# A change to a kernel

A Trainium2 kernel in raw Bass. Each change is traced through the code before it is run; then its result is given, and at the end why.

## The inputs

From the reference program:

~~~python
kernel_name = 'mk_prb_d1_jaxref_r4_5739b7'
~~~

The reference program's inputs, by name, type and shape:

~~~text
L0_attn_x: float32 [2, 4096, 256]
L0_attn_W_qkv: float32 [256, 768]
L0_attn_b_qkv: float32 [768]
L0_ffn_W_exp: float32 [256, 1024]
L0_ffn_b_exp: float32 [1024]
L0_ffn_up_weights: float32 [10, 512, 2, 2]
L0_ffn_up_bias: float32 [1024]
L0_ffn_down_weights: float32 [10, 512, 2, 2]
L0_ffn_W_con: float32 [1024, 256]
L0_ffn_b_con: float32 [256]
L0_ffn_down_bias: float32 [256]
~~~

## The kernel

This version passes the check below. Parts that the changes do not touch are left out, as marked.

~~~python
from contextlib import ExitStack
from itertools import accumulate
import concourse.bass as bass
from concourse import mybir
F32 = mybir.dt.float32
BF16 = mybir.dt.bfloat16
F32R = mybir.dt.float32r
F16 = mybir.dt.float16
I32 = mybir.dt.int32
ALU = mybir.AluOpType
ACT = mybir.ActivationFunctionType
AX_X = mybir.AxisListType.X
P = 128
# ... lines 14 to 21 stand in the diff
        self.engine, self.sem, self.done = engine, sem, done
    def __call__(self, instruction):
        self.done = self.done + 1
        instruction.then_inc(self.sem, 1)
        self.engine.wait_ge(self.sem, self.done)
def attention_and_butterfly_ffn(nc, x, w_qkv, b_qk_columns, b_v, w_exp, b_exp, up_planes, up_bias_columns, down_planes,
                                w_con_t, b_con, down_bias, out):
    B, N, D = x.shape
    HD = D // HEADS
    KD = D // P
    TILES = B * N // P
    CT = BANK // P
    CHUNKS = TILES // CT
    HID = w_exp.shape[1]
    HT = HID // P
    STAGES = up_planes.shape[0]
    PAIRS = HID // 2
    QB = 2048
    SUPER = B * N * HEADS // QB
    QG = QB // BANK
    QT = QB // P
    KT = N // P
# ... lines 44 to 49 stand in the diff
    UNITS = KT // 2
    EXPS = QG * KT
    PIECES = N // BANK
    TILES_ALL = SUPER * QT
    UNITS_ALL = SUPER * UNITS
    TURN_TILE = 1
    AHEAD = QT + 3
    COLUMNS = PIECES - 1
    PAIRS_OF_TILE = PIECES // 2
# ... lines 59 to 66 stand in the diff
    v_dram = nc.dram_tensor("v_columns", [CHUNKS, P, CT, D], F32, kind="Internal").ap()
    xnt_dram = nc.dram_tensor("xn_transposed", [P, KD, B * N], F32, kind="Internal").ap()
    x_tiles = x.rearrange("b (t p) d -> p (b t) d", p=P)
    out_tiles = out.rearrange("b (t p) d -> p (b t) d", p=P)
    with ExitStack() as ctx:
        before_ffn = ctx.enter_context(ExitStack())
        def sb(name, shape, dt=F32, until=ctx):
            return until.enter_context(nc.sbuf_tensor(name, shape, dt))
        def sem(name):
            return ctx.enter_context(nc.semaphore(name))
# ... lines 77 to 94 stand in the diff
        def row(vector, n=P):
            return vector.rearrange("(a d) -> a d", a=1).to_broadcast([n, vector.shape[0]])
        k_minus = sb("k_minus", [P, 2, BANK], F16, until=prepare)
        wqkv_high = sb("wqkv_high", [P, KD, 3 * D], F32R, until=prepare)
        wqkv_low = sb("wqkv_low", [P, KD, 3 * D], F32R, until=prepare)
        xt_high = sb("xt_high", [P, 2 * KD, BANK], F32R, until=prepare)
        xt_low = sb("xt_low", [P, 2 * KD, BANK], F32R, until=prepare)
# ... lines 102 to 116 left out
        k_kept = sb("k_kept", [P, KD, BANK], until=prepare)
        diff_parts = sb("diff_parts", [P, KD * PARTS, BANK], F16, until=prepare)
        ones_sq = sb("ones_sq", [P, P], until=prepare)
        heads_of = sb("heads_of", [P, P // HD], until=prepare)
        bias_sq = sb("bias_sq", [P, 2 * KD, P // HD], until=prepare)
        lengths = sb("lengths", [P, 2 * HEADS], until=prepare)
        powers = sb("powers", [P, 2 * HEADS], until=prepare)
# ... lines 124 to 138 stand in the diff
            for half in halves:
# ... lines 140 to 146 stand in the diff
        ps_xt, ps_qk, ps_v = psum[:, 0:2, :], psum[:, 2:6, :], psum[:, 6:8, :]
        s_w = sem("weights_loaded")
        s_minus = sem("minus_k_made")
        s_ident = sem("ident_made")
# ... lines 151 to 159 left out
        s_scaled = sem("w_qk_and_b_qk_scaled")
# ... lines 161 to 177 left out
        s_v = sem("v_done")
        s_parts_out = [sem(f"parts_stored{n}") for n in range(2 * KD)]
# ... lines 180 to 188 stand in the diff
        def chunk_loop(step):
            for c in range(CHUNKS):
                step(c, c // 2, c % 2, min(c, 2), CHUNKS - c)
        IN_ROW = CHUNKS // B
        DIFF_FROM, DIFF_TO = IN_ROW - 2, IN_ROW - 1
        with nc.Block() as block:
# ... lines 195 to 207 stand in the diff
                                        base=0, pattern=[[-HD, P // HD]], channel_multiplier=1).then_inc(s_ident, 1)
                pool.wait_ge(s_ident, 9)
                nc.gpsimd.affine_select(out=heads_of[:, :], in_=heads_of[:, :], compare_op=ALU.is_ge, fill=0.0,
                                        base=HD - 1, pattern=[[HD, P // HD]], channel_multiplier=-1).then_inc(s_ident, 1)
                pool.wait_ge(s_ident, IDENT)
# ... lines 213 to 221 left out
            def _(sp):
# ... lines 223 to 232 left out
                def step(c, i, p, before, left):
# ... lines 234 to 240 left out
                    for m in range(2 * KD):
                        sp.wait_ge(s_parts, 2 * KD * c + m + 1)
                        rows = bass.ds(D * b + P * (m % KD), P)
                        dst = (q_dram if m < KD else k_dram)[:, rows, bass.ds(BANK * of_row, BANK)]
                        sp.dma_start(dst.rearrange("n r k -> r n k"), parts[:, PARTS * m:PARTS * m + PARTS, :])\
                          .then_inc(s_parts_out[m], 16)
                    if of_row == DIFF_TO:
                        for k in range(KD):
                            sp.wait_ge(s_diff_low, KD * b + k + 1)
                            rows = bass.ds(D * b + P * k, P)
# ... lines 251 to 264 left out
            def _(act):
# ... lines 266 to 270 left out
                def normalise(c, p):
# ... lines 272 to 274 left out
                    for t in range(CT):
                        nc.scalar.activation(xn[:, CT * p + t, :], x_tile(c, t), ACT.Identity, bias=nbias[:, p, t:t + 1],
                                             scale=rstd[:, p, t:t + 1]).then_inc(s_xn, 1)
# ... lines 278 to 291 left out
                nc.scalar.activation(powers[:, :], lengths[:, :], ACT.Sqrt, scale=2.0).then_inc(s_root, 1)
                act.wait_ge(s_scaled, 1)
# ... lines 294 to 296 left out
                def step(c, i, p, before, left):
                    for m in range(2 * KD):
# ... lines 299 to 301 left out
                        if c == 0 and m == 0:
                            act.wait_ge(s_scaled, 2)
# ... lines 304 to 308 left out
                        deviation(c + 2, p)
                        normalise(c + 2, p)
# ... lines 311 to 317 stand in the diff
                    if of_row == DIFF_TO:
                        for k in range(KD):
# ... lines 320 to 325 left out
            def _(dve):
# ... lines 327 to 338 left out
                def scale_mean(c, p):
# ... lines 340 to 344 left out
                    nc.vector.scalar_tensor_tensor(nbias[:, p, :], mv[:, CT * p:CT * p + CT, 0], -1.0, rstd[:, p, :],
                                                   ALU.mult, ALU.mult).then_inc(s_nbias, 1)
# ... lines 347 to 357 left out
                dve.wait_ge(s_ident, IDENT)
                nc.vector.scalar_tensor_tensor(squares, wqkv[:, :, 0:2 * D], float(D), wqkv[:, :, 0:2 * D], ALU.mult, ALU.mult)\
                  .then_inc(s_squares, 1)
                scaled = Chain(dve, s_scales)
                scaled(nc.vector.tensor_tensor(bias_scale[:, :], bqk[:, :], bqk[:, :], ALU.mult))
                nc.vector.tensor_tensor(bias_sq[:, :, :], bias_scale[:, :].unsqueeze(2).to_broadcast([P, 2 * KD, P // HD]),
                                        heads_of[:, :].unsqueeze(1).to_broadcast([P, 2 * KD, P // HD]), ALU.mult)\
                  .then_inc(s_squares, 1)
                dve.wait_ge(s_lengths_ps, 2)
                scaled(nc.vector.tensor_reduce(lengths[:, :], ps_lengths.rearrange("p (h d) -> p h d", d=HD), axis=AX_X, op=ALU.add))
                scaled(nc.vector.scalar_tensor_tensor(lengths[:, :], lengths[:, :], 1e-30, ps_bias, ALU.add, ALU.add))
# ... lines 369 to 376 stand in the diff
                    scaled(nc.vector.tensor_tensor(w, w, scale_of, ALU.mult))
                nc.vector.tensor_tensor(own_scale[:, :, :], scales[:, :].rearrange("p (m j) -> p m j", m=2 * KD),
                                        heads_of[:, :].unsqueeze(1).to_broadcast([P, 2 * KD, P // HD]), ALU.mult)\
                  .then_inc(s_scaled, 1)
# ... lines 381 to 388 stand in the diff
                      .then_inc(s_wq, 1)
                low_turned(0, 0)
                bv_pair = bv[:, :].unsqueeze(1).to_broadcast([P, 2, D])
# ... lines 392 to 396 left out
                def step(c, i, p, before, left):
# ... lines 398 to 406 left out
                    for m in range(KD, 2 * KD):
                        k = m - KD
                        if of_row == DIFF_FROM:
                            dve.wait_ge(s_high, 2 * KD * c + m + 1)
                            nc.vector.tensor_copy(k_kept[:, k, :], ps_qk[:, m, :]).then_inc(s_kept, 1)
# ... lines 412 to 432 left out
            def _(pe):
                def transposes(c, p, first=False):
# ... lines 435 to 438 left out
                    for k in range(KD):
                        for t in range(CT):
                            last = nc.tensor.transpose(ps_xt[:, k, P * t:P * t + P],
# ... lines 442 to 446 left out
                for k in range(KD):
                    last = nc.tensor.matmul(ps_lengths, ones_sq[:, :], squares[:, k, :], start=(k == 0), stop=(k == KD - 1))
# ... lines 449 to 452 left out
                def step(c, i, p, before, left):
# ... lines 454 to 458 left out
                    for m in range(2 * KD):
                        if m == KD and left > 1:
                            transposes(c + 1, 1 - p)
                        for n, (w, x, k) in enumerate(passes):
                            last = nc.tensor.matmul(ps_qk[:, m, :], w[:, k, P * m:P * m + P], x[:, KD * p + k, :],
                                                    start=(n == 0), stop=(n == len(passes) - 1))
                        last.then_inc(s_qk_ps, 1)
                    if before:
                        pe.wait_ge(s_v, 2 * c)
                    for t in range(CT):
                        for n, (w, x, k) in enumerate(passes):
                            last = nc.tensor.matmul(ps_v[:, t // 2, (t % 2) * D:(t % 2) * D + D],
                                                    x[:, KD * p + k, P * t:P * t + P],
                                                    w[:, k, 2 * D:3 * D], start=(n == 0), stop=(n == len(passes) - 1))
                        if t % 2:
                            last.then_inc(s_v_ps, 1)
                chunk_loop(step)
        prepare.close()
# ... lines 477 to 489 stand in the diff
        fold = sb("fold", [P, 3, PAIRS], until=before_ffn)
        merged = sb("merged", [P, BANK], BF16, until=before_ffn)
        before_ffn.close()
        gelus = sb("gelus", [P, 2, BANK])
        hidden_high = sb("hidden_high", [P, HT, BANK], F32R)
        hidden_low = sb("hidden_low", [P, HT, BANK], F32R)
# ... lines 496 to 499 left out
        ps_s = psum[:, 0:4, :]
        ps_max = psum[:, 4:7, :]
        ps_o = psum[:, 7, :]
        PIECE = [(1, 0), (1, 1), (0, 0), (1, 2), (0, 1), (0, 2), (1, 3), (0, 3)]
        DIFFERENCE, MERGED = 3, 6
        SCORE = [(r // 2 % 2, 2 * (r // 4) + r % 2) for r in range(2 * QG)]
        LAST_OF_HALF = [max(r for r in range(2 * QG) if SCORE[r][0] == h) for h in range(2)]
        use_of, by_vector, by_scalar, bank_of, use_before, last_in = {}, [], [], [], [], {}
        def use(what, vector):
# ... lines 509 to 522 left out
        for n in range(PAIRED, TILES_ALL + TURN_TILE + 1):
            if n % QT == TURN_TILE:
                use(("neg", n // QT - 1), True)
            for j in range(PIECES if n < TILES_ALL else 0):
                if j != DIFFERENCE:
                    use((n, j), True)
                elif n + 1 < TILES_ALL:
                    use((n + 1, j), False)
        vector_uses, scalar_uses = list(accumulate(by_vector)), list(accumulate(by_scalar))
        def region(n):
# ... lines 533 to 538 stand in the diff
        s_vc = [sem(f"v_cols_loaded{n}") for n in range(2)]
        s_set = sem("constants_set")
        s_region = sem("region_multiplied")
# ... lines 542 to 544 left out
        s_fin = sem("maxima_finished")
        s_neg_in = sem("neg_rows_in_place")
        s_score = sem("scores_multiplied")
        s_exp = sem("exps_done")
# ... lines 549 to 551 left out
        s_evac = sem("sums_added")
# ... lines 553 to 559 left out
        s_wt = sem("w_down_split")
        s_wu_high = sem("w_up_high_parts")
# ... lines 562 to 569 stand in the diff
        s_xp = sem("xn_split")
        s_xnt2 = [sem(f"xn_transposed_loaded{n}") for n in range(2)]
# ... lines 572 to 582 left out
                for p in range(2):
                    step(2 * i + p, i, p, False)
# ... lines 585 to 591 stand in the diff
            for p in range(2):
                engine.wait_ge(s_v_out[p], 16 * CHUNKS // 2)
                engine.wait_ge(s_xt_out[p], 16 * CHUNKS // 2)
# ... lines 595 to 605 stand in the diff
                pool.dma_start(w_up[0:1, 2, :], row(b_exp, 1)).then_inc(s_wld, 16)
                pool.dma_start(w_down_t[:, :, :], w_con_t.rearrange("(k p) n -> p k n", p=P)).then_inc(s_wld, 16)
# ... lines 608 to 610 left out
                mult, add = ALU.mult, ALU.add
                def load_planes(n):
                    _, _, src, s = turns[n]
                    flat = src[s].rearrange("a b k -> (a b k)")
                    pool.dma_start(planes[:, n % 2, :, :].rearrange("p a k -> p (a k)"), row(flat)).then_inc(s_plane[n % 2], 16)
                def fold_weights(k):
# ... lines 617 to 619 left out
                    pair = w[:, :, :].rearrange("p r (n two s) -> p r n two s", two=2, s=stride)
# ... lines 621 to 626 left out
                    if k % 6 == 0:
# ... lines 628 to 633 left out
                        nc.gpsimd.tensor_tensor(tmp(0), a, plane(0, 0), mult).then_inc(s_fold, 1)
                        chain.done += 1
                    if k % 6 == 1:
                        nc.gpsimd.tensor_tensor(tmp(1), b, plane(0, 1), mult).then_inc(s_fold, 1)
# ... lines 638 to 646 left out
                def scale_and_add(s):
                    pool.wait_ge(s_recip, s + 1)
                    dims = o_t[:, :, 0:HD]
                    chain(nc.gpsimd.tensor_tensor(dims, dims, recip[:, :].unsqueeze(2).to_broadcast([P, QT, HD]), ALU.mult))
                    dst = y[:, s:s + 1, :].rearrange("p o (t d) -> p (o t) d", d=HD)
# ... lines 652 to 657 stand in the diff
                pool.wait_ge(s_evac, SUPER)
            @block.sync
            def _(sp):
                def load_v(n, slot):
                    b, head = divmod(n, HEADS)
                    for c in range(IN_ROW):
                        src = v_dram[IN_ROW * b + c, :, :, HD * head:HD * head + HD]
                        at = KT * slot + CT * c
                        sp.dma_start(v_cols[:, at:at + CT, 0:HD], src).then_inc(s_vc[slot], 16)
# ... lines 667 to 682 stand in the diff
                    head, more = s // 2 + 1, s + 2 < SUPER
# ... lines 684 to 691 stand in the diff
                        load_v(head, head % 2)
                    if s + 1 < SUPER:
                        place_neg(s + 1)
# ... lines 695 to 703 stand in the diff
                    sp.dma_start(xnt2[:, KD * p:KD * p + KD, :], xnt_dram[:, :, bass.ds(BANK * c, BANK)]).then_inc(s_xnt2[p], 16)
# ... lines 705 to 722 left out
            @block.scalar
# ... lines 724 to 735 stand in the diff
                    if nth >= QG:
                        act.wait_ge(s_region_free, vector_uses[use_of[(nth - QG) // PAIRS_OF_TILE, "second",
                                                                      (nth - QG) % PAIRS_OF_TILE]])
                    nc.scalar.activation(probs[:, 1, BANK * (nth % QG):BANK * (nth % QG) + BANK],
                                         region(use_of[n, "apart", i]), ACT.Relu).then_inc(s_spilled, 1)
                def rectify(n):
                    act.wait_ge(s_diff_ps, spilled(n))
                    if n >= PAIRED + 2:
                        act.wait_ge(s_region_free, vector_uses[use_of[n - 2, MERGED]])
                    nc.scalar.activation(spill[:, n % 2, :], region(use_of[n, DIFFERENCE]), ACT.Relu).then_inc(s_spilled, 1)
# ... lines 746 to 750 left out
                act.wait_ge(s_ones_in, 16 * 4)
                act.wait_ge(s_region_free, vector_uses[use_of[PAIRED - 1, "second", PAIRS_OF_TILE - 1]])
# ... lines 753 to 780 left out
            def _(dve):
                def reduce_piece(n, j):
                    use = use_of[n, j]
                    column = COLUMNS * (n % QT) + j - (j > DIFFERENCE)
                    largest = maxima[:, n // QT % 2, column:column + 1]
                    if j == MERGED:
                        dve.wait_ge(s_spilled, spilled(n))
                        dve.wait_ge(s_region, vector_uses[use])
                        nc.vector.tensor_tensor_reduce(merged[:, :], region(use), spill[:, n % 2, :], 1.0, LOWEST,
                                                       ALU.add, ALU.max, accum_out=largest).then_inc(s_region_free, 1)
                    else:
                        dve.wait_ge(s_region, vector_uses[use])
                        nc.vector.tensor_reduce(largest, region(use), axis=AX_X, op=ALU.max).then_inc(s_region_free, 1)
                def reduce_pair(n, i):
                    use, nth = use_of[n, "second", i], PAIRS_OF_TILE * n + i
                    column = COLUMNS * (n % QT) + i
                    dve.wait_ge(s_spilled, nth + 1)
                    dve.wait_ge(s_region, vector_uses[use])
                    at = 2 * BANK + BANK // 2 * (nth % QG)
                    largest_of_pair = probs[:, 0, at:at + BANK // 2].bitcast(BF16)
                    nc.vector.tensor_tensor_reduce(largest_of_pair, region(use), probs[:, 1, BANK * (nth % QG):BANK * (nth % QG) + BANK],
                                                   1.0, LOWEST, ALU.add, ALU.max,
                                                   accum_out=maxima[:, n // QT % 2, column:column + 1]).then_inc(s_region_free, 1)
                def negate(m):
                    dve.wait_ge(s_region_free, vector_uses[use_of[(QT - 1, "second", PAIRS_OF_TILE - 1) if m == 0 else
# ... lines 806 to 824 stand in the diff
                    if s > 0:
                        dve.wait_ge(s_evac, s)
                    nc.vector.transpose(o_t[:, :, :].rearrange("p t v -> p (t v)"), ps_o).then_inc(s_o_free, 1)
                def invert(s):
                    dve.wait_ge(s_o_free, s + 1)
                    nc.vector.reciprocal(recip[:, :], o_t[:, :, HD]).then_inc(s_recip, 1)
                def split_w_up(k):
# ... lines 832 to 837 stand in the diff
                                            ALU.subtract).then_inc(s_wu, 1)
                def split_w_down(m):
                    dve.wait_ge(s_wt_ps, m + 1)
                    nc.vector.tensor_copy(w_down_high[:, m, :], turned_weights(m)).then_inc(s_wt_high, 1)
                    dve.wait_ge(s_wt_high, m + 1)
                    nc.vector.tensor_tensor(w_down_low[:, m, :], turned_weights(m), w_down_high[:, m, :].bitcast(F32),
                                            ALU.subtract).then_inc(s_wt, 1)
                def add_bias():
                    dve.wait_ge(s_bup, 16)
                    dve.wait_ge(s_bias_ps, 1)
                    nc.vector.tensor_tensor(bias_up[:, 1, :], bias_up[:, 0, :], psum[:, 4, 0:HT], ALU.add).then_inc(s_bias, 1)
                def split_xn(c, i, p):
                    slot = slice(KD * p, KD * p + KD)
                    dve.wait_ge(s_xnt2[p], 16 * (i + 1))
                    nc.vector.tensor_copy(xn_high[:, slot, :], xnt2[:, slot, :]).then_inc(s_xp_high, 1)
# ... lines 853 to 887 left out
                def step(c, i, p, left):
                    for m in range(HT):
                        dve.wait_ge(s_h_high, HT * c + m + 1)
# ... lines 891 to 896 left out
                    nc.vector.tensor_tensor(tiles, ps_d[:, :, 0:D], tiles, ALU.add).then_inc(s_d, 1)
                dve.wait_ge(s_evac, SUPER)
# ... lines 899 to 904 left out
            def _(pe):
                def free_region(use):
                    before = use_before[use]
# ... lines 908 to 911 left out
                def pairs(n, i):
# ... lines 913 to 919 stand in the diff
                            rows = slice(lower, lower + ROWS)
# ... lines 921 to 927 stand in the diff
                            elif keys is k_minus:
                                last.then_inc(s_diff_ps, 1)
                def piece(n, j):
                    if j == DIFFERENCE:
                        n += 1
                    if n >= TILES_ALL:
# ... lines 934 to 966 stand in the diff
                    head = s // 2
                    if at == 0 and half == 0:
                        if s > 0:
                            pe.wait_ge(s_o_free, s)
# ... lines 971 to 977 stand in the diff
                pe.wait_ge(s_k[0], 16 * K_LOADS)
# ... lines 979 to 982 left out
                def turn_weights(m):
                    if m == 0:
                        pe.wait_ge(s_evac, SUPER - 2)
                        pe.wait_ge(s_region_free, vector_uses[use_of["neg", SUPER - 1]])
                    if m >= 3:
                        pe.wait_ge(s_wt, m - 2)
                    for k in range(KD):
                        last = nc.tensor.transpose(turned_weights(m)[:, P * k:P * k + P], w_down_t[:, k, P * m:P * m + P], ident[:, :])
                    last.then_inc(s_wt_ps, 1)
                def turn_bias():
                    pe.wait_ge(s_wt, HT)
                    for n in range(HT):
                        last = nc.tensor.matmul(psum[:, 4, n:n + 1], w_up[0:1, 2, P * n:P * n + P], one[0:1, 0:1],
                                                start=True, stop=True)
                    last.then_inc(s_bias_ps, 1)
                piece(PAIRED - 1, DIFFERENCE)
                for n in range(PAIRED, AHEAD):
# ... lines 1000 to 1003 left out
                    if n == AHEAD - 2:
                        pe.wait_ge(s_ones_in, 16 * 4)
                        pe.wait_ge(s_region_free, PAIRS_OF_TILE * PAIRED)
                        pe.wait_ge(s_spilled, PAIRS_OF_TILE * PAIRED)
                        for r in range(QG):
# ... lines 1009 to 1015 stand in the diff
                        neg_to_rows(n // QT - 1)
# ... lines 1017 to 1040 left out
                def up(c, i, p, first):
                    pe.wait_ge(s_xp, c + 1)
                    for m in range(HT):
# ... lines 1044 to 1049 left out
                        for n, (w, x, k) in enumerate(passes):
                            last = nc.tensor.matmul(ps_h[:, m % 4, :], w[:, k, P * m:P * m + P], x[:, KD * p + k, :],
                                                    start=(n == 0), stop=(n == len(passes) - 1))
                        last.then_inc(s_h_ps, 1)
                def down(c, p, first):
# ... lines 1055 to 1059 left out
                    for m in range(HT):
                        pe.wait_ge(s_h_low, HT * c + m + 1)
                        for t in range(CT):
                            for n, (h, w) in enumerate(((hidden_high, w_down_high), (hidden_low, w_down_high),
                                                        (hidden_high, w_down_low))):
                                last = nc.tensor.matmul(ps_d[:, t, 0:D], h[:, m, P * t:P * t + P], w[:, m, :],
# ... lines 1066 to 1080 left out
    D = L0_attn_x.shape[-1]
    data = {
        "x": np.asarray(L0_attn_x), "w_qkv": np.asarray(L0_attn_W_qkv), "b_qk_columns": columns(L0_attn_b_qkv[:2 * D]),
        "b_v": np.asarray(L0_attn_b_qkv[2 * D:]),
        "w_exp": np.asarray(L0_ffn_W_exp), "b_exp": np.asarray(L0_ffn_b_exp),
        "up_planes": planes(L0_ffn_up_weights), "up_bias_columns": columns(L0_ffn_up_bias),
        "down_planes": planes(L0_ffn_down_weights),
# ... lines 1088 to 1101 left out
~~~

## The check

Each version is built for the chip and then run in the instruction-level simulator with its race detector on. The run must end, and the outputs must be finite and agree with the reference within bounds. A version can fail by a data race, a semaphore race, a deadlock, NaN or inf, wrong values, a read of memory that it has not written, or a refusal by the build. The simulator fills memory that was never written with NaN and refuses most reads of bytes that still belong to an earlier tile.

## Change 1, to the kernel above

~~~diff
--- before.py
+++ after.py
@@ -14,8 +14,7 @@
 BANK = 512
 EPS = 1e-5
 HEADS = 16
-BOUND_LOG = 15
-SHIFT_UNIT = 2.0 ** BOUND_LOG
+BOUND = 2.0 ** 15
 EXPONENT_BITS = 0x7F800000
 class Chain:
     def __init__(self, engine, sem, done=0):
@@ -44,6 +43,7 @@
     PARTS = 2
     ROWS = 3 * HD
     VW = 32
+    SUMMED = HD + 1
     MAX_PARTS = 2
     HALF_N = N // 2
     HALF_P = P // 2
@@ -59,8 +59,8 @@
     PAIRED = QT + TURN_TILE
     WEIGHT_OPS = 36
     LOWEST = -3.4e38
-    BEFORE_PLANES = (BANK // 2 + 4 * QB + 2 * QT * COLUMNS + 2 * KT * VW + QB // 2 + HALF_N // 2 + BANK // 2 + QT * VW + QT
-                     + MAX_PARTS * QT // 2 + P // 2 + QT + 2 * BANK) - (2 * BANK + 2 * HT * BANK)
+    BEFORE_PLANES = (BANK // 2 + 4 * QB + 2 * QT * COLUMNS + 2 * KT * VW + QB + HALF_N + BANK // 2 + QT * VW + QT
+                     + MAX_PARTS * QT // 2 + P + QT + 2 * BANK) - (2 * BANK + 2 * HT * BANK)
     q_dram = nc.dram_tensor("q_parts", [PARTS, B * D, N], F16, kind="Internal").ap()
     k_dram = nc.dram_tensor("k_parts", [PARTS, B * D, N], F16, kind="Internal").ap()
     diff_dram = nc.dram_tensor("k_difference_parts", [PARTS, B * D, BANK], F16, kind="Internal").ap()
@@ -77,18 +77,17 @@
         psum = ctx.enter_context(nc.psum_tensor("psum", [P, 8, BANK], F32))
         y = sb("y", [P, TILES, D])
         ident = sb("ident", [P, P])
-        ident_half = sb("ident_half", [P, P], F16)
+        ident_bf = sb("ident_bf", [P, P], BF16)
         one = sb("one", [1, 2])
         warm = sb("warm", [1, 2])
         w_up = sb("w_up", [P, 3, HID])
         w_down_t = sb("w_down_t", [P, KD, HID])
-        rows_a = sb("q_rows0_1", [P, 2, QB], F16)
-        rows_b = sb("q_rows2_k_rows0", [P, 2, QB], F16)
-        q_rows = [rows_a[:, 0, :], rows_a[:, 1, :], rows_b[:, 0, :]]
-        k_rows = [rows_b[:, 1, :]]
-        w_up_low = sb("w_up_low", [P, KD, HID], F32R)
-        w_down_low = sb("w_down_low", [P, HT, D], F32R)
-        exp_scale = sb("exp_scale", [P, HEADS])
+        q_halves = sb("q_halves", [P, 2, QB], F16)
+        k_halves = sb("k_halves", [P, 2, HALF_N], F16)
+        q_rows = [sb("q_rows0", [P, QB], F32R)]
+        k_rows = [sb("k_rows0", [P, HALF_N], F32R)]
+        unscales = sb("unscales", [P, 2 * HEADS])
+        max_scale = sb("max_scale", [P, HEADS])
         bias_up = sb("bias_up", [P, 2, HT])
         k_diff = [sb("k_diff0", [P, BANK], F16, until=before_ffn)]
         prepare = ctx.enter_context(ExitStack())
@@ -124,15 +123,15 @@
         scales = sb("scales", [P, 2 * HEADS], until=prepare)
         own_scale = sb("own_scale", [P, 2 * KD, P // HD], until=prepare)
         bias_scale = sb("bias_scale", [P, 2 * KD], until=prepare)
-        s_q = [sem(f"q_rows_loaded{n}") for n in range(4)]
-        s_k = [sem(f"k_rows_loaded{n}") for n in range(2)]
+        s_q = [sem(f"q_halves_loaded{n}") for n in range(2)]
+        s_k = [sem(f"k_halves_loaded{n}") for n in range(2)]
         LOADS, K_LOADS = 6, 9
         def load_q(sp, head, half, slot, halves=(0, 1)):
             rows = bass.ds(HD * head, HD)
             for lower in (HALF_P * n for n in halves):
                 for first, part in enumerate((0, 0, 1)):
                     src = q_dram[part, rows, QB * half:QB * half + QB]
-                    dst = q_rows[slot][lower + HD * first:lower + HD * first + HD, :]
+                    dst = q_halves[lower + HD * first:lower + HD * first + HD, slot, :]
                     sp.dma_start(dst, src).then_inc(s_q[slot], 16)
         def load_k(sp, head, slot, halves=(0, 1), difference=True):
             rows = bass.ds(HD * head, HD)
@@ -140,7 +139,7 @@
                 for first, part in enumerate((0, 1, 0)):
                     src = k_dram[part, rows, HALF_N * half:HALF_N * half + HALF_N]
                     lower = HALF_P * half + HD * first
-                    sp.dma_start(k_rows[slot][lower:lower + HD, :], src).then_inc(s_k[slot], 16)
+                    sp.dma_start(k_halves[lower:lower + HD, slot, :], src).then_inc(s_k[slot], 16)
             for first, part in enumerate((0, 1, 0)) if difference else ():
                 lower = HALF_P + HD * first
                 sp.dma_start(k_diff[slot][lower:lower + HD, :], diff_dram[part, rows, :]).then_inc(s_k[slot], 16)
@@ -180,9 +179,9 @@
         s_v_out = [sem(f"v_stored{n}") for n in range(2)]
         s_xt_out = [sem(f"xt_stored{n}") for n in range(2)]
         def from_chunk(m):
-            return ps_qk[:, m, :].rearrange("p (k t) -> p k t", t=QT) if m < KD else ps_qk[:, m, :]
+            return ps_qk[:, m, :].rearrange("p (k t) -> p t k", t=QT) if m < KD else ps_qk[:, m, :]
         def in_chunk_order(m, dst):
-            return dst.rearrange("p (t k) -> p k t", t=QT) if m < KD else dst
+            return dst.rearrange("p (t k) -> p t k", t=QT) if m < KD else dst
         IDENT = 10
         squares = xnt[:, KD:2 * KD, :]
         ps_lengths, ps_bias = psum[:, 6, :], psum[:, 7, 0:2 * HEADS]
@@ -195,13 +194,13 @@
             @block.gpsimd
             def _(pool):
                 nc.gpsimd.memset(ident[:, :], 0.0).then_inc(s_ident, 1)
-                nc.gpsimd.memset(ident_half[:, :], 0.0).then_inc(s_ident, 1)
+                nc.gpsimd.memset(ident_bf[:, :], 0.0).then_inc(s_ident, 1)
                 nc.gpsimd.memset(one[:, :], 1.0).then_inc(s_ident, 1)
                 nc.gpsimd.memset(eps[:, :], EPS).then_inc(s_ident, 1)
                 nc.gpsimd.memset(ones_sq[:, :], 1.0).then_inc(s_ident, 1)
                 nc.gpsimd.memset(heads_of[:, :], 1.0).then_inc(s_ident, 1)
                 pool.wait_ge(s_ident, 6)
-                for m in (ident, ident_half):
+                for m in (ident, ident_bf):
                     nc.gpsimd.affine_select(out=m[:, :], in_=m[:, :], compare_op=ALU.not_equal, fill=1.0,
                                             base=0, pattern=[[-1, P]], channel_multiplier=1).then_inc(s_ident, 1)
                 nc.gpsimd.affine_select(out=heads_of[:, :], in_=heads_of[:, :], compare_op=ALU.is_ge, fill=0.0,
@@ -311,7 +310,7 @@
                     if left == 1:
                         act.wait_ge(s_k[0], 16 * K_LOADS)
                         for lower in (0, HALF_P):
-                            keys = k_rows[0][lower:lower + ROWS, :].rearrange("p (c two k) -> p c two k", two=2, k=BANK)
+                            keys = k_halves[lower:lower + ROWS, 0, :].rearrange("p (c two k) -> p c two k", two=2, k=BANK)
                             nc.scalar.activation(k_minus[lower:lower + ROWS, :, :], keys[:, :, 1, :], ACT.Copy, scale=-1.0)\
                               .then_inc(s_minus, 1)
                     b, of_row = c // IN_ROW, c % IN_ROW
@@ -369,8 +368,8 @@
                 dve.wait_ge(s_root, 1)
                 scaled(nc.vector.tensor_scalar(powers[:, :].bitcast(I32), powers[:, :].bitcast(I32), EXPONENT_BITS, None,
                                                ALU.bitwise_and))
-                scaled(nc.vector.reciprocal(scales[:, :], powers[:, :]))
-                scaled(nc.vector.tensor_scalar(scales[:, :], scales[:, :], SHIFT_UNIT / 2, None, ALU.mult))
+                scaled(nc.vector.tensor_scalar(unscales[:, :], powers[:, :], 2.0 / BOUND, None, ALU.mult))
+                scaled(nc.vector.reciprocal(scales[:, :], unscales[:, :]))
                 scale_of = scales[:, :].unsqueeze(2).to_broadcast([P, 2 * HEADS, HD])
                 for k in range(KD):
                     w = wqkv[:, k, 0:2 * D].rearrange("p (h d) -> p h d", d=HD)
@@ -381,8 +380,8 @@
                 dve.wait_ge(s_scaled, 1)
                 scaled(nc.vector.tensor_reduce(bias_scale[:, :], own_scale[:, :, :], axis=AX_X, op=ALU.add))
                 scaled(nc.vector.tensor_tensor(bqk[:, :], bqk[:, :], bias_scale[:, :], ALU.mult))
-                nc.vector.scalar_tensor_tensor(exp_scale[:, :], powers[:, 0:HEADS], 4.0 / SHIFT_UNIT ** 2,
-                                               powers[:, HEADS:2 * HEADS], ALU.mult, ALU.mult).then_inc(s_scaled, 1)
+                nc.vector.tensor_tensor(max_scale[:, :], unscales[:, 0:HEADS], unscales[:, HEADS:2 * HEADS], ALU.mult)\
+                  .then_inc(s_scaled, 1)
                 for k in range(KD):
                     dve.wait_ge(s_wq_high, k + 1)
                     nc.vector.tensor_tensor(wqkv_low[:, k, :], wqkv[:, k, :], wqkv_high[:, k, :].bitcast(F32), ALU.subtract)\
@@ -477,13 +476,13 @@
         probs = sb("probs", [P, 4, QG * BANK], until=before_ffn)
         maxima = sb("maxima", [P, 2, QT * COLUMNS], until=before_ffn)
         v_cols = sb("v_cols", [P, 2 * KT, VW], until=before_ffn)
-        q_rows += [sb("q_rows3", [P, QB], F16, until=before_ffn)]
-        k_rows += [sb("k_rows1", [P, HALF_N], F16, until=before_ffn)]
+        q_rows += [sb("q_rows1", [P, QB], F32R, until=before_ffn)]
+        k_rows += [sb("k_rows1", [P, HALF_N], F32R, until=before_ffn)]
         k_diff += [sb("k_diff1", [P, BANK], F16, until=before_ffn)]
         o_t = sb("o_t", [P, QT, VW], until=before_ffn)
         neg_max = sb("neg_max", [P, QT], until=before_ffn)
-        neg_parts = sb("neg_parts", [P, MAX_PARTS * QT], F16, until=before_ffn)
-        neg_rows = sb("neg_rows", [MAX_PARTS * QT, P], F16, until=before_ffn)
+        neg_parts = sb("neg_parts", [P, MAX_PARTS * QT], BF16, until=before_ffn)
+        neg_rows = sb("neg_rows", [MAX_PARTS * QT, P], F32R, until=before_ffn)
         recip = sb("recip", [P, QT], until=before_ffn)
         spill = sb("spill", [P, 2, BANK], until=before_ffn)
         planes = sb("planes", [P, 2, 4, PAIRS], until=before_ffn)
@@ -533,6 +532,8 @@
             return psum[:, bank_of[n], :]
         def spilled(n):
             return PAIRS_OF_TILE * PAIRED + n - PAIRED + 1
+        s_qx = sem("q_rows_expanded")
+        s_kx = sem("k_rows_expanded")
         s_lowest = sem("maxima_preset")
         s_ones = sem("k_ones_made")
         s_ones_in = sem("k_ones_in_place")
@@ -562,8 +563,10 @@
         s_wu = sem("w_up_split")
         s_bias_ps = sem("bias_row_turned")
         s_bias = sem("bias_added")
-        w_up_high = rows_a[:, :, :].rearrange("p a n -> p (a n)").bitcast(F32R).rearrange("p (k n) -> p k n", k=KD)
-        w_down_high = rows_b[:, :, :].rearrange("p a n -> p (a n)").bitcast(F32R).rearrange("p (m d) -> p m d", m=HT)
+        w_up_high, w_up_low = (rows.rearrange("p (k n) -> p k n", k=KD) for rows in (
+            q_rows[0][:, :], q_halves[:, :, :].rearrange("p a n -> p (a n)").bitcast(F32R)))
+        w_down_high, w_down_low = (rows.rearrange("p (m d) -> p m d", m=HT) for rows in (
+            k_halves[:, :, :].rearrange("p a n -> p (a n)").bitcast(F32R), k_rows[0][:, :]))
         ps_h = psum[:, 0:4, :]
         ps_d = psum[:, 4:8, :]
         s_xp_high = sem("xn_high_parts")
@@ -585,7 +588,6 @@
         LAST = UNITS_ALL - UNITS
         def turned_weights(m):
             return psum[:, 4 + m % 3, 0:D]
-        shift_units = probs[0:MAX_PARTS, 2, 0:QB // 2].bitcast(F16)
         def wait_for_stores(engine):
             for m in range(2 * KD):
                 engine.wait_ge(s_parts_out[m], 16 * CHUNKS)
@@ -595,11 +597,31 @@
         with nc.Block() as block:
             @block.gpsimd
             def _(pool):
+                q_chain, k_chain = Chain(pool, s_qx), Chain(pool, s_kx)
+                def expand_q(m):
+                    if m > 1:
+                        pool.wait_ge(s_exp, EXPS * (m - 1))
+                    pool.wait_ge(s_q[m % 2], 16 * LOADS * (m // 2 + 1))
+                    head = m // 2 % HEADS
+                    for lower in (0, HALF_P):
+                        rows = slice(lower, lower + ROWS)
+                        q_chain(nc.gpsimd.tensor_scalar(q_rows[m % 2][rows, :], q_halves[rows, m % 2, :],
+                                                        unscales[rows, head:head + 1], None, ALU.mult))
+                def expand_k(n):
+                    if n > 1:
+                        pool.wait_ge(s_exp, EXPS * 2 * (n - 1))
+                    pool.wait_ge(s_k[n % 2], 16 * K_LOADS * (n // 2 + 1))
+                    head = HEADS + n % HEADS
+                    for lower in (0, HALF_P):
+                        rows = slice(lower, lower + ROWS)
+                        k_chain(nc.gpsimd.tensor_scalar(k_rows[n % 2][rows, :], k_halves[rows, n % 2, :],
+                                                        unscales[rows, head:head + 1], None, ALU.mult))
+                expand_k(0)
+                expand_q(0)
                 wait_for_stores(pool)
-                nc.gpsimd.memset(shift_units, SHIFT_UNIT).then_inc(s_ones, 1)
+                nc.gpsimd.memset(probs[0:MAX_PARTS, 2, :], 1.0).then_inc(s_ones, 1)
                 ones = Chain(pool, s_set)
                 ones(nc.gpsimd.memset(v_cols[:, :, HD:HD + 1], 1.0))
-                ones(nc.gpsimd.memset(v_cols[:, :, HD + 1:VW], 0.0))
                 chain = Chain(pool, s_fold)
                 chain(nc.gpsimd.memset(w_up[:, 2, :], 0.0))
                 pool.dma_start(w_up[:, 0:KD, :], w_exp.rearrange("(k p) n -> p k n", p=P)).then_inc(s_wld, 16)
@@ -652,6 +674,12 @@
                     nc.gpsimd.tensor_tensor(dst, dst, dims, ALU.add).then_inc(s_evac, 1)
                 load_planes(0)
                 for s in range(SUPER):
+                    if s > 0:
+                        pool.wait_ge(s_evac, s)
+                    if s + 1 < SUPER:
+                        if s % 2 == 1:
+                            expand_k((s + 1) // 2)
+                        expand_q(s + 1)
                     for k in range(WEIGHT_OPS * s, min(WEIGHT_OPS * s + WEIGHT_OPS, 6 * len(rows_of_turns))):
                         fold_weights(k)
                     scale_and_add(s)
@@ -667,16 +695,16 @@
                 def place_neg(m):
                     sp.wait_ge(s_region_free, vector_uses[use_of["neg", m]])
                     for lower in (0, HALF_P):
-                        dst = q_rows[m % 4][lower + ROWS:lower + ROWS + MAX_PARTS, :]
-                        sp.dma_start(dst, neg_rows[:, :]).then_inc(s_neg_in, 16)
+                        dst = q_rows[m % 2][lower + ROWS:lower + ROWS + MAX_PARTS, :].bitcast(F32)
+                        sp.dma_start(dst, neg_rows[:, :].bitcast(F32)).then_inc(s_neg_in, 16)
                 wait_for_stores(sp)
                 load_q(sp, 0, 1, 1)
                 sp.wait_ge(s_ones, 1)
                 for slot in range(2):
                     for lower in (0, HALF_P):
-                        dst = k_rows[slot][lower + ROWS:lower + ROWS + MAX_PARTS, :]
-                        sp.dma_start(dst, shift_units).then_inc(s_ones_in, 16)
-                sp.wait_ge(s_set, 2)
+                        dst = k_rows[slot][lower + ROWS:lower + ROWS + MAX_PARTS, :].bitcast(F32)
+                        sp.dma_start(dst, probs[0:MAX_PARTS, 2, :]).then_inc(s_ones_in, 16)
+                sp.wait_ge(s_set, 1)
                 load_v(0, 0)
                 place_neg(0)
                 for s in range(SUPER):
@@ -684,8 +712,10 @@
                     if s > 0:
                         sp.wait_ge(s_exp, EXPS * s)
                     if more:
-                        load_q(sp, head, s % 2, (s + 2) % 4)
+                        sp.wait_ge(s_qx, 2 * (s + 1))
+                        load_q(sp, head, s % 2, s % 2)
                     if more and s % 2 == 0:
+                        sp.wait_ge(s_kx, 2 * head)
                         load_k(sp, head, head % 2)
                         if s > 0:
                             sp.wait_ge(s_pv, KT * s)
@@ -695,9 +725,8 @@
                 sp.dma_start(bias_up[:, 0, :], up_bias_columns).then_inc(s_bup, 16)
                 sp.wait_ge(s_neg_in, 2 * 16 * SUPER)
                 sp.wait_ge(s_ones_in, 16 * 4)
-                for n in range(4):
-                    sp.wait_ge(s_q[n], 16 * LOADS * SUPER // 4)
                 for n in range(2):
+                    sp.wait_ge(s_q[n], 16 * LOADS * SUPER // 2)
                     sp.wait_ge(s_k[n], 16 * K_LOADS * SUPER // 4)
                     sp.wait_ge(s_vc[n], 16 * IN_ROW * SUPER // 4)
                 def load(c, p):
@@ -724,12 +753,11 @@
             def _(act):
                 def exp(u, r):
                     half, g = SCORE[r]
-                    head = u // UNITS // 2 % HEADS
                     if g == 0 and u >= 2:
                         act.wait_ge(s_pv, 2 * (u - 2) + half + 1)
                     act.wait_ge(s_score, 2 * QG * u + r + 1)
                     nc.scalar.activation(probs[:, 2 * (u % 2) + half, BANK * g:BANK * g + BANK],
-                                         ps_s[:, r % 4, :], ACT.Exp, scale=exp_scale[:, head:head + 1]).then_inc(s_exp, 1)
+                                         ps_s[:, r % 4, :], ACT.Exp).then_inc(s_exp, 1)
                 def rectify_pair(n, i):
                     nth = PAIRS_OF_TILE * n + i
                     act.wait_ge(s_diff_ps, nth + 1)
@@ -806,19 +834,22 @@
                                                                   (QT * m + QT - 1, PIECES - 1)]])
                     nc.vector.tensor_reduce(neg_max[:, :], maxima[:, m % 2, :].rearrange("p (t r) -> p t r", t=QT),
                                             axis=AX_X, op=ALU.max, negate=True).then_inc(s_fin, 1)
+                def unscale(m):
+                    head = m // 2 % HEADS
+                    return max_scale[:, head:head + 1]
                 def high_part(m):
                     dve.wait_ge(s_fin, FIN * m + 1)
-                    nc.vector.tensor_scalar(neg_parts[:, 0:QT], neg_max[:, :], 1.0 / SHIFT_UNIT, None, ALU.mult).then_inc(s_fin, 1)
+                    nc.vector.tensor_scalar(neg_parts[:, 0:QT], neg_max[:, :], unscale(m), None, ALU.mult).then_inc(s_fin, 1)
                 def low_part(m):
                     dve.wait_ge(s_fin, FIN * m + 2)
-                    nc.vector.scalar_tensor_tensor(neg_parts[:, QT:2 * QT], neg_max[:, :], 1.0 / SHIFT_UNIT, neg_parts[:, 0:QT],
+                    nc.vector.scalar_tensor_tensor(neg_parts[:, QT:2 * QT], neg_max[:, :], unscale(m), neg_parts[:, 0:QT],
                                                    ALU.mult, ALU.subtract).then_inc(s_fin, 1)
                 def copy_rows(m):
                     use = use_of["neg", m]
                     if m > 0:
                         dve.wait_ge(s_neg_in, 2 * 16 * m)
                     dve.wait_ge(s_region, vector_uses[use])
-                    turned = region(use)[0:MAX_PARTS * QT, 0:P // 2].bitcast(F16)
+                    turned = region(use)[0:MAX_PARTS * QT, 0:P // 2].bitcast(BF16)
                     nc.vector.tensor_copy(neg_rows[:, :], turned).then_inc(s_region_free, 1)
                 def turn(s):
                     dve.wait_ge(s_pv, KT * s + KT)
@@ -832,6 +863,8 @@
                     if k == 0:
                         dve.wait_ge(s_evac, SUPER - 2)
                         dve.wait_ge(s_score, 2 * QG * LAST)
+                        dve.wait_ge(s_qx, 2 * SUPER)
+                        dve.wait_ge(s_kx, SUPER)
                     nc.vector.tensor_copy(w_up_high[:, k, :], w_up[:, k, :]).then_inc(s_wu_high, 1)
                     dve.wait_ge(s_wu_high, k + 1)
                     nc.vector.tensor_tensor(w_up_low[:, k, :], w_up[:, k, :], w_up_high[:, k, :].bitcast(F32),
@@ -913,7 +946,8 @@
                     m, t = divmod(n, QT)
                     if t == 0 and i == 0:
                         pe.wait_ge(s_q[m], 16 * LOADS)
-                    for what, keys, second in (("apart", k_rows[0], 0), ("apart", k_minus, 1), ("second", k_rows[0], 1)):
+                    k_first = k_halves[:, 0, :]
+                    for what, keys, second in (("apart", k_first, 0), ("apart", k_minus, 1), ("second", k_first, 1)):
                         for pair in (i, i + 1):
                             half, two = PAIR[pair]
                             lower, at = HALF_P * half, BANK * (2 * two + second)
@@ -921,7 +955,7 @@
                             operand = k_minus[rows, two, :] if keys is k_minus else keys[rows, at:at + BANK]
                             if keys is not k_minus:
                                 free_region(use_of[n, what, pair])
-                            last = nc.tensor.matmul(region(use_of[n, what, pair]), q_rows[m][lower:lower + ROWS, P * t:P * t + P],
+                            last = nc.tensor.matmul(region(use_of[n, what, pair]), q_halves[lower:lower + ROWS, m, P * t:P * t + P],
                                                     operand, start=keys is not k_minus, stop=what == "second" or keys is k_minus)
                             if what == "second":
                                 last.then_inc(s_region, 1)
@@ -934,33 +968,35 @@
                         return
                     m, t = divmod(n, QT)
                     if t == 0 and j == DIFFERENCE:
-                        pe.wait_ge(s_q[m % 4], 16 * LOADS * (m // 4 + 1))
+                        pe.wait_ge(s_q[m % 2], 16 * LOADS * (m // 2 + 1))
                         pe.wait_ge(s_k[m // 2 % 2], 16 * K_LOADS * (m // 4 + 1))
                     half, chunk = PIECE[j]
                     lower, at = HALF_P * half, m // 2 % 2
-                    keys = k_diff[at] if j == DIFFERENCE else k_rows[at][:, BANK * chunk:BANK * chunk + BANK]
+                    keys = k_diff[at] if j == DIFFERENCE else k_halves[:, at, BANK * chunk:BANK * chunk + BANK]
                     free_region(use_of[n, j])
-                    nc.tensor.matmul(region(use_of[n, j]), q_rows[m % 4][lower:lower + ROWS, P * t:P * t + P],
+                    nc.tensor.matmul(region(use_of[n, j]), q_halves[lower:lower + ROWS, m % 2, P * t:P * t + P],
                                      keys[lower:lower + ROWS, :], start=True, stop=True)\
                       .then_inc(s_diff_ps if j == DIFFERENCE else s_region, 1)
                 def neg_to_rows(m):
                     use = use_of["neg", m]
                     pe.wait_ge(s_fin, FIN * (m + 1))
                     free_region(use)
-                    turned = region(use)[0:MAX_PARTS * QT, 0:P // 2].bitcast(F16)
-                    nc.tensor.transpose(turned, neg_parts[:, :], ident_half[:, :]).then_inc(s_region, 1)
+                    turned = region(use)[0:MAX_PARTS * QT, 0:P // 2].bitcast(BF16)
+                    nc.tensor.transpose(turned, neg_parts[:, :], ident_bf[:, :]).then_inc(s_region, 1)
                 def score(u, r):
                     if u >= UNITS_ALL:
                         return
                     s, e = u // UNITS, 2 * QG * u + r
                     half, g = SCORE[r]
                     if u % UNITS == 0 and r == 0:
+                        pe.wait_ge(s_qx, 2 * (s + 1))
+                        pe.wait_ge(s_kx, 2 * (s // 2 + 1))
                         pe.wait_ge(s_neg_in, 2 * 16 * (s + 1))
                     if e >= 4:
                         pe.wait_ge(s_exp, e - 3)
                     lower, key = HALF_P * half, P * (u % UNITS)
                     nc.tensor.matmul(ps_s[:, r % 4, :], k_rows[s // 2 % 2][lower:lower + ROWS + MAX_PARTS, key:key + P],
-                                     q_rows[s % 4][lower:lower + ROWS + MAX_PARTS, BANK * g:BANK * g + BANK],
+                                     q_rows[s % 2][lower:lower + ROWS + MAX_PARTS, BANK * g:BANK * g + BANK],
                                      start=True, stop=True).then_inc(s_score, 1)
                 def sums(u, half):
                     s, at = divmod(u, UNITS)
@@ -971,7 +1007,8 @@
                         pe.wait_ge(s_vc[head % 2], 16 * IN_ROW * (head // 2 + 1))
                     pe.wait_ge(s_exp, 2 * QG * u + LAST_OF_HALF[half] + 1)
                     for g in range(QG):
-                        last = nc.tensor.matmul(ps_o[VW * g:VW * g + VW, :], v_cols[:, KT * (head % 2) + UNITS * half + at, :],
+                        last = nc.tensor.matmul(ps_o[VW * g:VW * g + SUMMED, :],
+                                                v_cols[:, KT * (head % 2) + UNITS * half + at, 0:SUMMED],
                                                 probs[:, 2 * (u % 2) + half, BANK * g:BANK * g + BANK],
                                                 start=(at == 0 and half == 0), stop=(at == UNITS - 1 and half == 1))
                     last.then_inc(s_pv, 1)
@@ -1009,7 +1046,7 @@
                             score(0, r)
                 for r in range(QG, 2 * QG):
                     score(0, r)
-                pe.wait_ge(s_set, 2)
+                pe.wait_ge(s_set, 1)
                 for u in range(UNITS_ALL):
                     n = u + AHEAD
                     if n % QT == TURN_TILE and n // QT <= SUPER:
~~~

### Trace

1. Hunks in order.
- `BOUND` replaces `SHIFT_UNIT`; `SUMMED = HD + 1` is added; `BEFORE_PLANES` grows for wider q_rows1, k_rows1 and neg_rows.
- Buffers: `ident_bf` BF16; `q_halves`, `k_halves` F16; `q_rows[0]`, `k_rows[0]` F32R; `unscales`, `max_scale`. `w_up_low` and `w_down_low` lose their own tensors.
- `s_q` has 2 semaphores; `load_q` and `load_k` write the halves.
- `from_chunk` and `in_chunk_order` both use "p t k".
- `k_minus` reads `k_halves`.
- `unscales` and `max_scale` are computed on VectorE.
- `q_rows1`, `k_rows1`, `neg_rows` become F32R, `neg_parts` BF16.
- New `s_qx`, `s_kx`; split weights alias `q_rows[0]`, `q_halves`, `k_halves`, `k_rows[0]`.
- Pool gains `expand_q`, `expand_k`; a ones memset goes into `probs[0:2, 2, :]`; the zero memset of `v_cols[:, :, HD+1:VW]` is removed.
- SP uses slots modulo 2 and waits on `s_qx`, `s_kx`.
- `exp` loses its scale; the neg parts use `max_scale`; `split_w_up` gains waits.
- PE maxima read the halves, `score` reads the expanded rows, `sums` writes `SUMMED` partitions per group.

2. Sizes. `squares` feeds a 512-column matmul over `2 * D`, so D = 256, KD = 2, HD = 16, ROWS = 48, SUMMED = 17. PIECE has 8 entries, so N = 4096, HALF_N = 2048, KT = 32, UNITS = 16, QG = 4, QT = 16, EXPS = 128. Check: 2·QG·UNITS = 128 exps per super-block, which agrees.

3. Space. Before, the persistent tensors were 8 + 8 KiB of rows plus two low tensors. If `rows_a` (8 KiB) held `w_up_high` as [KD, HID] in four bytes, HID = 1024 and each low tensor was 8 KiB, 32 KiB in all. Now there are four tensors of 8 KiB, also 32 KiB. The attention phase grows by 4 + 4 KiB plus 256 bytes. The full total cannot be formed because declarations are left out. All four aliases are 2048 four-byte elements, matching [2, 1024] and [8, 256].

4. Operands. The Pool `tensor_scalar` reads F16 at partitions 0..47 or 64..111, with its pointer scalar on the same partitions, all in SBUF. The DMAs into F32R rows are viewed as F32 on both sides, so no cast is asked of SP. Whether Pool may write F32R, or whether F32R data placed by DMA or memset may feed a matmul, the Trainium skill does not say. `probs[0:2, 2, :]` is 2048 fp32 columns and matches HALF_N.

5. Does `expand_k(0)` read `unscales` unordered? It waits on `s_k[0] >= 144`. Those loads carry k parts, which come from matmuls on weights scaled by `scales`, and `scales` follows `unscales` through the `scaled` chain. The order holds through that chain. The first loads themselves stand in lines left out.

6. Reload of `q_halves`. At s, SP waits `s_exp >= 128·s` and `s_qx >= 2(s+1)`, then loads block s+2 into slot s%2. Expansion of block s is the (2s+1)th and (2s+2)th increment, so that reader is done. Are PE's maxima of block s done? For s ≥ 1, `s_exp >= 128·s` alone could leave a doubt. However, `place_neg(s)` ran on SP in the previous trip (before the loop for s = 0) and waited for `use_of["neg", s]`, which follows all maxima of block s. That wait covers it.

7. Can that reload deadlock? With n = u + 19, block s+2 (tile 16(s+2)) has its DIFFERENCE piece issued one tile early, at n = 16s+31, u = 16s+12, inside block s. The load needs exps of block s−1 and the expansion of block s. Pool expands block s in its trip s−1 after `s_evac >= s−1` and `s_exp >= 128(s−1)`. Scores of block s need the same expansion, and it depends only on earlier work. For s = 0: `expand_q(1)` waits `s_q[1] >= 96` from `load_q(sp, 0, 1, 1)`. `expand_k(1)` at s = 1 waits `s_k[1] >= 144`, loaded at s = 0 after `s_kx >= 2`. No cycle appears. The weight folds of trip s−1 come after the expansions, and `scale_and_add(s−2)` comes before them.

8. Writes into `q_rows[m%2]`. `expand_q(m)` waits `s_exp >= 128(m−1)`, so scores of block m−2 are complete. `place_neg(s+1)` writes partitions 48..49 and 112..113 of slot (s+1)%2, after SP waited `s_exp >= 128·s`, which covers block s−1. The partitions are disjoint from the expansion's. `expand_k(n)` waits 128·2(n−1), covering blocks 2n−4 and 2n−3. Final counts: `s_qx` = 2·SUPER, `s_kx` = 2·(SUPER/2) = SUPER, as `split_w_up` waits.

9. Arithmetic. `scales` = 1/`unscales`, so expansion restores true q and k. `max_scale` is the product of the two unscales, the ones rows carry 1.0, and exp needs no scale. The shift is two BF16 parts and cancels in the normalisation. Both chunk views change alike, so the element pairing is the same.

10. The `sums` output. `ps_o = psum[:, 7, :]`. Before, each matmul wrote `ps_o[32g:32g+32, :]`, all 128 partitions, with zero columns of `v_cols` filling 17..31. Now it writes `ps_o[32g:32g+17, :]`: partitions 0..16, 32..48, 64..80, 96..112. The reader is unchanged: `nc.vector.transpose(o_t[...], ps_o)` reads all 128 partitions and 512 columns. Who wrote partitions 17..31 of each quadrant? In the first block `ps_v = psum[:, 6:8, :]` is written by matmuls with output `ps_v[:, t // 2, (t % 2) * D:(t % 2) * D + D]`. For t = 2 and 3 that is bank 7, columns 0..255 and 256..511, on all 128 partitions. `psum` is a single tensor alive throughout, so those bytes are written, finite and under the same name. The Trainium skill, "PSUM — Partial Sum Buffer", states that a first matmul clears bits and not data, and that unwritten bytes of the region keep their old data and stay readable. The leftovers land in `o_t[:, :, 17:32]`; `invert` reads column 16 and `scale_and_add` columns 0..15. `v_cols` columns 17..31 are no longer read. No unwritten read arises.

11. Aliased weights. `split_w_up(0)` waits `s_score >= 8·LAST`, where LAST = UNITS_ALL − 16, so scores of all blocks but the last are done. SUPER is even, so the last block uses `q_rows[1]`, and `q_rows[0]` is free. `q_halves` is free after `s_qx >= 2·SUPER` and the last maxima, which precede the last neg step. `w_down_low` now lies in `k_rows[0]`. The last head index is SUPER/2 − 1 = 16B − 1, odd, so slot 1 serves the last two blocks. `k_rows[0]` was last read in block SUPER−3, and `turn_weights(0)` waits `s_evac >= SUPER − 2` and the last neg use, which also clears `k_halves`. Those waits order both writes.

12. Pool neighbours. `Chain` waits after each expansion. The ones memset into `probs[0:2, 2, :]` is overwritten by exps only after `act.wait_ge(s_ones_in, 16 * 4)`. `s_set` now reaches 1, and its waiters ask for 1. `s_q[n]` waits stay at whole groups of 96, with the next load into a slot gated as in step 6.

13. Weighing. No printed line gives a certain fault. The riskiest new accesses are the `q_halves` reload, closed by the wait in `place_neg(s)` and `sp.wait_ge(s_qx, 2 * (s + 1))`, and the full read of `ps_o`, closed by the `ps_v` matmuls. Open risks remain in SBUF space, the F32R operand rules and F32R precision in the scores. The forecast is a pass.

Verdict before the run: it passes the check (chance of passing: 57 in 100).

### Result

The version passed the check. It also gave the right result on a Trainium2 chip.

## Why change 1 passed

A near version failed with a data race:

~~~text
RaceCondition: Serialization hazard (Pool instruction with Q7 core 0 writing SBUF partitions 64-79 then Pool instruction with Q7 core 4 writing SBUF partitions 64-79): the earlier instruction is Pool instruction #36 and engine Pool is only synchronized with Pool instructions through #32 when the current instruction issues; two Q7 cores both reading, or both writing, the same 16 SBUF partitions at the same time can corrupt data and hang the Pool engine (seen on trn2 hardware). Make the Pool engine wait for the earlier instruction's completion before it issues the current one.
Earlier instruction:
[cut]
~~~

From that version to this one:

~~~diff
--- before.py
+++ after.py
@@ -598,4 +598,5 @@
             @block.gpsimd
             def _(pool):
+                q_chain, k_chain = Chain(pool, s_qx), Chain(pool, s_kx)
                 def expand_q(m):
                     if m > 1:
@@ -605,6 +606,6 @@
                     for lower in (0, HALF_P):
                         rows = slice(lower, lower + ROWS)
-                        nc.gpsimd.tensor_scalar(q_rows[m % 2][rows, :], q_halves[rows, m % 2, :], unscales[rows, head:head + 1],
-                                                None, ALU.mult).then_inc(s_qx, 1)
+                        q_chain(nc.gpsimd.tensor_scalar(q_rows[m % 2][rows, :], q_halves[rows, m % 2, :],
+                                                        unscales[rows, head:head + 1], None, ALU.mult))
                 def expand_k(n):
                     if n > 1:
@@ -614,6 +615,6 @@
                     for lower in (0, HALF_P):
                         rows = slice(lower, lower + ROWS)
-                        nc.gpsimd.tensor_scalar(k_rows[n % 2][rows, :], k_halves[rows, n % 2, :], unscales[rows, head:head + 1],
-                                                None, ALU.mult).then_inc(s_kx, 1)
+                        k_chain(nc.gpsimd.tensor_scalar(k_rows[n % 2][rows, :], k_halves[rows, n % 2, :],
+                                                        unscales[rows, head:head + 1], None, ALU.mult))
                 expand_k(0)
                 expand_q(0)
@@ -674,4 +675,6 @@
                 load_planes(0)
                 for s in range(SUPER):
+                    if s > 0:
+                        pool.wait_ge(s_evac, s)
                     if s + 1 < SUPER:
                         if s % 2 == 1:
~~~

The place closest to breaking is on Pool, where `expand_k(0)` and `expand_q(0)` issue four `tensor_scalar` instructions over `rows = slice(lower, lower + ROWS)`, partitions 0..47 and 64..111. In a Pool compute instruction the Q7 cores are counted from the operand's start partition, so in an expansion with `lower = HALF_P` core 0 writes partitions 64..79. An instruction that starts at partition 0 and spans 128 partitions, such as `memset(v_cols[:, :, HD:HD + 1], 1.0)`, writes them with core 4.

The deciding rule comes from the message: two Q7 cores both writing, or both reading, the same 16 partitions at once is a hazard even in different tensors, and it is real on trn2.

In the near version the expansions ended in a bare `.then_inc(s_qx, 1)` or `.then_inc(s_kx, 1)`, and Pool did not wait on them. The message puts #36 first and synchronisation only through #32, a gap of four. The earlier instruction is likely the upper half of `expand_q(0)`, and the later one likely that memset.

Here `q_chain` and `k_chain` wrap each expansion, and `Chain` runs `self.engine.wait_ge(self.sem, self.done)` after it, so the expansion completes before Pool's next instruction issues. The second difference, `pool.wait_ge(s_evac, s)`, covers the opposite order. The last add of `scale_and_add(s - 1)` spans 128 partitions, and Pool now waits for it before the next expansions issue. The message does not report that pair, because its earlier instruction starts at partition 64. The kernel before the change had no expansions. The near version on a chip: not run.

The trace in hindsight. Step 12 named the deciding line, "`Chain` waits after each expansion", but never said what it prevents. No step raised the hazard between Q7 cores, and step 13 ranked the `q_halves` reload and the `ps_o` read as riskiest. Step 3 derived HID = 1024 from a bitcast and could not form the total. Steps 5 and 7 rested on first loads and a PE loop in left-out lines. The build and the simulator settle space and the F32R operand rules. The chip run settles F32R precision for these inputs.

To carry over. When a change adds Pool compute instructions whose operands start at a partition other than 0, count the Q7 cores from that start and compare them with the neighbouring Pool instructions. Where different cores write or read the same 16 partitions, even in different tensors, check that Pool waits on the earlier instruction's completion.
